# A change to a kernel

A Trainium2 kernel in raw Bass. Each change is traced through the code before it is run; then its result is given, and at the end why.

## The inputs

The reference program's inputs, by name, type and shape:

~~~text
x: float32 [4, 256, 128]
ctx_1024: float32 [4, 512, 128]
L0_attn_Wq: float32 [128, 128]
L0_attn_bq: float32 [128]
L0_attn_Wk: float32 [128, 128]
L0_attn_bk: float32 [128]
L0_attn_Wv: float32 [128, 128]
L0_attn_bv: float32 [128]
L0_attn_Wo: float32 [128, 128]
L0_attn_bo: float32 [128]
L0_xattn_Wq: float32 [128, 128]
L0_xattn_bq: float32 [128]
L0_xattn_Wk: float32 [128, 128]
L0_xattn_bk: float32 [128]
L0_xattn_Wv: float32 [128, 128]
L0_xattn_bv: float32 [128]
L0_ffn_Wr: float32 [8, 128]
L0_ffn_br: float32 [8]
L0_ffn_W1: float32 [8, 512, 128]
L0_ffn_b1: float32 [8, 512]
L0_ffn_W2: float32 [8, 128, 512]
L0_ffn_b2: float32 [8, 128]
~~~

## The kernel

This version passes the check below. Parts that the changes do not touch are left out, as marked.

~~~python
from contextlib import ExitStack
import concourse.bass as bass
from concourse import mybir
F32 = mybir.dt.float32
BF16 = mybir.dt.bfloat16
I32 = mybir.dt.int32
U32 = mybir.dt.uint32
ALU = mybir.AluOpType
ACT = mybir.ActivationFunctionType
AX = mybir.AxisListType
P = 128
B, S, D = 4, 256, 128
NT = S // P
TILES = B * NT
H = 16
DK = D // H
SK = 512
KT = SK // P
E, FF = 8, 512
FC = FF // P
PARTS = 3
TERM = PARTS * PARTS * DK
MROW = 96
VW = 32
EPS = 1e-5
DECAY = 0.25
SHUT = -1e30
CEIL = 1e30
UNITS = [(0, 0, 4), (0, 4, 4), (1, 0, 8), (0, 8, 4), (0, 12, 4), (1, 8, 8)]
NU = len(UNITS)
KBUF = 3
EBUF = 7
def schedule():
    out = [("proj", 0, 0), ("proj", 1, 0), ("ctx", 0, 0), ("ctx", 1, 0)]
    out += [("max", 0, u) for u in range(NU)] + [("shift", 0, 0)]
    for b in range(B + 1):
        c = b - 1
        row = [("exp", b, 0), ("pv", c, 2), ("max", b + 1, 0), ("pv", c, 3), ("evac", c, 0), ("proj", b + 2, 0),
               ("exp", b, 1), ("turn", c, 0), ("max", b + 1, 1), ("back", c, 0),
               ("exp", b, 2), ("out", c, 0), ("max", b + 1, 2),
               ("exp", b, 3), ("x1t", c, 0), ("max", b + 1, 3), ("q2", c, 0),
               ("exp", b, 4), ("pv", b, 0), ("max", b + 1, 4), ("relu", c, 0),
               ("exp", b, 5), ("pv", b, 1), ("max", b + 1, 5), ("shift", b + 1, 0),
               ("cross", c, 0), ("ctx", b + 2, 0), ("x2t", c, 0), ("route", c, 0)]
        out += [p for p in row if 0 <= p[1] < B]
    return out
USES = {"proj": "mm", "ctx": "mm", "max": "s", "shift": "m", "exp": "s", "back": "m", "out": "m",
        "x1t": "m", "q2": "m", "relu": "s", "cross": "m", "x2t": "m", "route": "m"}
def slots(order):
    at = {"s": 0, "m": 0}
    out = {}
    for piece in order:
        for j, ring in enumerate(USES.get(piece[0], "")):
            out[(*piece, j)] = (at[ring] % 2, at[ring] // 2)
            at[ring] += 1
    return out, at
def decoder_kernel(nc, xtok, xT, ctxT, wts, cols, rows, w1T, w2T, b1c, b2r, out):
    order = schedule()
    place, used = slots(order)
    WQ, WK, WV, WO, XQ, XK, XV, WR = range(8)
    BQ, BK, XBQ, XBK = range(4)
    BV, BO, XBV, BR = range(4)
    parts_dram = nc.dram_tensor("parts_dram", [B, PARTS, 2, D, S], BF16, kind="Internal").ap()
    with ExitStack() as ctx:
        def sb(name, shape, dt=F32):
            return ctx.enter_context(nc.sbuf_tensor(name, shape, dt))
        def psum(name, cols_):
            return ctx.enter_context(nc.psum_tensor(name, [P, cols_], F32))
        def sem(name):
            return ctx.enter_context(nc.semaphore(name))
# ... lines 71 to 74 left out
        x_sb = sb("x_sb", [P, TILES, D])
        ctxT_sb = sb("ctxT_sb", [P, B * SK])
        w1_sb = sb("w1_sb", [P, E, FF])
        w2_sb = sb("w2_sb", [P, E, FC, D])
        b1_sb = sb("b1_sb", [P, E * FC])
        b2_sb = sb("b2_sb", [1, E, D])
        def W(i):
            return w_sb[:, i * D:(i + 1) * D] if i < WR else w_sb[:, WR * D:WR * D + E]
        def R(i):
            return rows_sb[:, i * D:(i + 1) * D] if i < BR else rows_sb[:, BR * D:BR * D + E]
        ident = sb("ident", [P, P])
        identb = sb("identb", [P, P], BF16)
        ones_row = sb("ones_row", [1, P])
        maskb = sb("maskb", [P, 4, P], BF16)
        delta = sb("delta", [P, S], I32)
        deltaf = sb("deltaf", [P, S])
        decay = sb("decay", [P, S])
        mhalf = sb("mhalf", [P, 16])
        rank8 = sb("rank8", [P, E])
        rank8i = sb("rank8i", [P, E], I32)
        bqs = sb("bqs", [P, 1])
        qk32 = sb("qk32", [P, 2, 2 * S])
# ... lines 97 to 99 left out
        kx = sb("kx", [P, KBUF, H, S], BF16)
# ... lines 101 to 103 left out
        es = sb("es", [P, EBUF, 1024])
# ... lines 105 to 108 left out
        xb = x_sb
        z = sb("z", [P, NT, D])
        stats = sb("stats", [P, NT, 6])
        mv = sb("mv", [P, NT, 2])
        rstd = sb("rstd", [P, NT])
        var = sb("var", [P, NT])
        stats4 = sb("stats4", [P, 4, 6])
        mv4 = sb("mv4", [P, 4, 2])
        var4 = sb("var4", [P, 4])
        rstd4 = sb("rstd4", [P, 4])
        x1 = sb("x1", [P, TILES, D])
# ... lines 120 to 124 left out
        x2 = sb("x2", [P, TILES, D])
        x2T = sb("x2T", [P, B * S])
        lg = sb("lg", [P, NT, E])
        lgmax = sb("lgmax", [P, NT])
        hot = sb("hot", [P, TILES, E])
        hT = es[:, 0:4, :].rearrange("p (i a) (b n) -> p i (a b) n", i=2, b=2)
        acc = x1
        yout = x_sb
        ps_s = [psum(f"ps_s{i}", 1024) for i in range(2)]
        ps_m = [psum(f"ps_m{i}", 512) for i in range(2)]
        ps_o = psum("ps_o", 1024)
        s_full = [sem(f"s_full{i}") for i in range(2)]
        s_free = [sem(f"s_free{i}") for i in range(2)]
        m_full = [sem(f"m_full{i}") for i in range(2)]
        m_free = [sem(f"m_free{i}") for i in range(2)]
        ring = {"s": (ps_s, s_full, s_free), "m": (ps_m, m_full, m_free)}
        ld_w = sem("ld_w")
        ld_rows = sem("ld_rows")
        ld_x0 = sem("ld_x0")
        ld_xT = sem("ld_xT")
        ld_x = sem("ld_x")
        ld_ctx = sem("ld_ctx")
        ld_ffn = sem("ld_ffn")
# ... lines 148 to 151 left out
        consts = sem("consts")
        zeroed = sem("zeroed")
        xb_ready = sem("xb_ready")
        decay_ready = sem("decay_ready")
        dve = sem("dve")
        var_ready = sem("var_ready")
        rstd_ready = sem("rstd_ready")
# ... lines 159 to 168 left out
        x2_ready = sem("x2_ready")
        hot_ready = sem("hot_ready")
        y_out = sem("y_out")
        done = sem("done")
        block = ctx.enter_context(nc.Block())
        def filled(eng, name, piece, j=0):
            slot, n = place[(*piece, j)]
            eng.wait_ge(ring[name][1][slot], n + 1)
            return ring[name][0][slot], ring[name][2][slot]
        def taken(eng, name, piece, j=0):
            slot, n = place[(*piece, j)]
            eng.wait_ge(ring[name][2][slot], n + 1)
        def vacant(pe, name, piece, j=0):
            slot, n = place[(*piece, j)]
            if n:
                pe.wait_ge(ring[name][2][slot], n)
            return ring[name][0][slot], ring[name][1][slot]
        @block.sync
        def _(sp):
            sp.dma_start(w_sb[:, 0:3 * D], wts[:, 0:3 * D]).then_inc(ld_x0, 16)
            sp.dma_start(xT_sb[:, 0:S], xT[:, 0:S]).then_inc(ld_x0, 16)
            sp.dma_start(cols_sb[:, :], cols).then_inc(ld_x0, 16)
            sp.dma_start(xT_sb[:, S:], xT[:, S:]).then_inc(ld_xT, 16)
            sp.dma_start(w_sb[:, 3 * D:], wts[:, 3 * D:]).then_inc(ld_w, 16)
            sp.dma_start(ctxT_sb[:, :], ctxT).then_inc(ld_ctx, 16)
            sp.dma_start(x_sb[:, :, :], xtok.rearrange("(n p) d -> p n d", p=P)).then_inc(ld_x, 16)
            for kind, b, _i in order:
                if kind == "proj":
                    sp.wait_ge(parts_ready, b + 1)
                    sp.dma_start(parts_dram[b].rearrange("i w p t -> p i w t"),
                                 parts[:, b % 2, :, :].rearrange("p i (w t) -> p i w t", w=2)).then_inc(stored[b], 16)
                    sp.wait_ge(stored[b], 16)
                    sp.wait_ge(zeroed, min(2 * b + 2, B + KBUF))
                    if b >= KBUF:
                        filled(sp, "s", ("exp", b - KBUF, NU - 1))
                    for i in range(PARTS):
                        for j in range(PARTS):
                            at = (PARTS * i + j) * DK
                            sp.dma_start(qx[at:at + DK, b % KBUF, :, :],
                                         parts_dram[b, i, 0].rearrange("(h d) t -> d h t", d=DK)).then_inc(spread[b], 16)
                            sp.dma_start(kx[at:at + DK, b % KBUF, :, :],
                                         parts_dram[b, j, 1].rearrange("(h d) t -> d h t", d=DK)).then_inc(spread[b], 16)
                    if b == 1:
                        sp.dma_start(w1_sb[:, :, :], w1T.rearrange("p (e f) -> p e f", e=E)).then_inc(ld_ffn, 16)
                        sp.dma_start(w2_sb[:, :, :, :],
                                     w2T.rearrange("p (e c d) -> p e c d", e=E, c=FC)).then_inc(ld_ffn, 16)
                        sp.dma_start(b1_sb[:, :], b1c).then_inc(ld_ffn, 16)
                        sp.dma_start(b2_sb[:, :, :], b2r.rearrange("(a e) d -> a e d", a=1)).then_inc(ld_ffn, 16)
                if kind == "shift":
                    taken(sp, "m", ("shift", b, 0))
                    for i in range(2):
                        sp.dma_start(qx[MROW + i:MROW + i + 1, b % KBUF, :, :].rearrange("o h (t q) -> o (h t) q", t=NT),
                                     mshift[:, b % 2, i, :]).then_inc(shifted[b], 16)
            for n in range(TILES):
                sp.wait_ge(y_out, n + 1)
                sp.dma_start(out[n * P:(n + 1) * P, :], yout[:, n, :]).then_inc(done, 16)
            sp.wait_ge(done, 16 * TILES)
        @block.gpsimd
        def _(pool):
            pool.dma_start(rows_sb[:, :], rows.partition_broadcast(P)).then_inc(ld_rows, 16)
            count = {}
            def own(ins, signal=pool_done):
                count[signal.name] = count.get(signal.name, 0) + 1
                ins.then_inc(signal, 1)
                pool.wait_ge(signal, count[signal.name])
            own(pool.memset(ident[:, :], 0.0))
            own(pool.memset(ones_row[:, :], 1.0))
# ... lines 236 to 241 left out
            for b in range(KBUF):
                own(pool.memset(qx[64:P, b, :, :].bitcast(U32), 0), zeroed)
                own(pool.memset(kx[64:P, b, :, :].bitcast(U32), 0))
                own(pool.memset(kx[MROW:MROW + 2, b, :, :], 1.0), zeroed)
                if b == 0:
                    own(pool.iota(delta[:, :], pattern=[[1, S]], base=0, channel_multiplier=-1))
                    own(pool.tensor_copy(deltaf[:, :], delta[:, :]))
                    own(pool.tensor_scalar(deltaf[:, :], deltaf[:, :], 1.0, None, ALU.max))
                    own(pool.memset(decay[:, :], -DECAY))
                    own(pool.tensor_tensor(decay[:, :], deltaf[:, :], decay[:, :], ALU.pow))
                    own(pool.affine_select(out=decay[:, :], in_=decay[:, :], compare_op=ALU.is_ge, fill=0.0, base=0,
                                           pattern=[[1, S]], channel_multiplier=-1), decay_ready)
                    own(pool.memset(mhalf[:, :], -0.5))
                    own(pool.iota(rank8i[:, :], pattern=[[-1, E]], base=E, channel_multiplier=0))
                    own(pool.tensor_copy(rank8[:, :], rank8i[:, :]), consts)
                    pool.wait_ge(ld_x, 16)
                    pool.wait_ge(ld_rows, 16)
                    own(pool.tensor_tensor(xb[:, :, :], x_sb[:, :, :],
                                           R(BO).unsqueeze(1).to_broadcast([P, TILES, D]), ALU.add), xb_ready)
            norms = 0
            for kind, b, u in order:
# ... lines 263 to 265 left out
                if kind in ("out", "cross"):
                    norms += 1
                    pool.wait_ge(var_ready, norms)
                    own(pool.tensor_tensor(rstd[:, :], var[:, :], mhalf[:, 0:NT], ALU.pow), rstd_ready)
            for _ in range(2):
                norms += 1
                pool.wait_ge(var_ready, norms)
                own(pool.tensor_tensor(rstd4[:, :], var4[:, :], mhalf[:, 0:4], ALU.pow), rstd_ready)
        @block.scalar
        def _(act):
            act.wait_ge(ld_x0, 48)
            act.activation(bqs[:, :], cols_sb[:, BQ:BQ + 1], ACT.Copy, scale=float(DK) ** -0.5).then_inc(qk_ready, 1)
            act.wait_ge(qk_ready, 1)
            n_sc = 0
            for piece in order:
# ... lines 281 to 322 left out
                if kind == "relu":
                    at, free = filled(act, "s", piece)
                    act.activation(sc2[:, :, :], at[:, :].rearrange("p (k q) -> p k q", k=KT), ACT.Relu).then_inc(free, 1)
                if kind == "x2t":
                    at, free = filled(act, "m", piece)
                    act.activation(x2T[:, b * S:(b + 1) * S], at[:, 0:S], ACT.Copy).then_inc(free, 1)
            act.wait_ge(ld_ffn, 64)
            s_at = used["s"]
            for half in range(2):
                for e in range(E):
                    i = half * E + e
                    for c in range(0, FC, 2):
                        k = s_at
                        s_at += 1
                        act.wait_ge(s_full[k % 2], k // 2 + 1)
                        if i >= 2 and c == 0:
                            m = used["m"] + i - 2
                            act.wait_ge(m_full[m % 2], m // 2 + 1)
                        for cc in range(2):
                            ins = act.activation(hT[:, i % 2, c + cc, :], ps_s[k % 2][:, cc * 512:(cc + 1) * 512], ACT.Relu,
                                                 bias=b1_sb[:, e * FC + c + cc:e * FC + c + cc + 1])
                        ins.then_inc(s_free[k % 2], 1)
        @block.tensor
        def _(pe):
            pe.wait_ge(ld_x0, 48)
            for piece in order:
# ... lines 349 to 458 left out
                if kind == "cross":
# ... lines 460 to 462 left out
                    for t in range(NT):
                        for k in range(KT):
                            mm = pe.matmul(at[:, t * D:(t + 1) * D], sc2[:, k, t * P:(t + 1) * P], v2[:, b % KBUF, k, :],
                                           start=(k == 0), stop=(k == KT - 1))
                    mm.then_inc(full, 1)
                if kind == "x2t":
                    pe.wait_ge(x2_ready, b + 1)
                    at, full = vacant(pe, "m", piece)
                    for t in range(NT):
                        mm = pe.transpose(at[:, t * P:(t + 1) * P], x2[:, b * NT + t, :], ident[:, :])
                    mm.then_inc(full, 1)
                if kind == "route":
                    taken(pe, "m", ("x2t", b, 0))
                    at, full = vacant(pe, "m", piece)
                    for t in range(NT):
                        mm = pe.matmul(at[:, t * E:(t + 1) * E], x2T[:, b * S + t * P:b * S + (t + 1) * P], W(WR),
                                       start=True, stop=True)
                    mm.then_inc(full, 1)
            pe.wait_ge(ld_ffn, 64)
            s_at, m_at = used["s"], used["m"]
            for half in range(2):
                for e in range(E):
                    i = half * E + e
                    for c in range(0, FC, 2):
                        k = s_at
                        s_at += 1
                        pe.wait_ge(s_free[k % 2], k // 2)
                        for cc in range(2):
                            mm = pe.matmul(ps_s[k % 2][:, cc * 512:(cc + 1) * 512], w1_sb[:, e, (c + cc) * P:(c + cc + 1) * P],
                                           x2T[:, half * 512:(half + 1) * 512], start=True, stop=True)
                        mm.then_inc(s_full[k % 2], 1)
                    k = m_at
                    m_at += 1
                    pe.wait_ge(m_free[k % 2], k // 2)
                    for q in (1, 2):
                        pe.wait_ge(s_free[(s_at - q) % 2], (s_at - q) // 2 + 1)
                    for t in range(4):
                        pe.matmul(ps_m[k % 2][:, t * D:(t + 1) * D], ones_row[:, :], b2_sb[:, e, :], start=True, stop=False)
                        for c in range(FC):
                            mm = pe.matmul(ps_m[k % 2][:, t * D:(t + 1) * D], hT[:, i % 2, c, t * P:(t + 1) * P],
                                           w2_sb[:, e, c, :], start=False, stop=(c == FC - 1))
                    mm.then_inc(m_full[k % 2], 1)
        @block.vector
        def _(v):
            link = [0]
            def own(ins):
                link[0] += 1
                ins.then_inc(dve, 1)
                v.wait_ge(dve, link[0])
            norms = [0]
            def layer_norm(dst, ready):
                for t in range(NT):
                    ins = v.bn_stats(stats[:, t, :], z[:, t, :])
                own(ins)
                for t in range(NT):
                    ins = v.bn_aggr(mv[:, t, :], stats[:, t, :])
                own(ins)
                norms[0] += 1
                v.tensor_scalar(var[:, :], mv[:, :, 1], EPS, None, ALU.add).then_inc(var_ready, 1)
                v.wait_ge(rstd_ready, norms[0])
                for t in range(NT):
                    ins = v.tensor_scalar(dst[:, t, :], z[:, t, :], mv[:, t, 0:1], rstd[:, t:t + 1],
                                          ALU.subtract, ALU.mult)
                ins.then_inc(ready, 1)
            v.memset(vx[:, :, :, :, :].rearrange("p b t h w -> p (b t h) w")[:, :, DK + 1:VW], 0.0)
            v.memset(vx[:, :, :, :, :].rearrange("p b t h w -> p (b t h) w")[:, :, DK:DK + 1], 1.0)
            v.wait_ge(consts, 2)
            for piece in order:
# ... lines 531 to 567 left out
                if kind == "shift":
                    mt, free = filled(v, "m", piece)
                    v.wait_ge(mhi_ready, b + 1)
                    v.scalar_tensor_tensor(out=mshift[:, b % 2, 1, :], in0=mt[0:2 * H, 0:P], scalar=-1.0,
                                           in1=mshift[:, b % 2, 0, :], op0=ALU.mult, op1=ALU.subtract).then_inc(free, 1)
                if kind == "exp":
                    taken(v, "s", piece)
                    if b == 0:
                        v.wait_ge(decay_ready, 1)
# ... lines 577 to 579 left out
                    v.scalar_tensor_tensor(out=e, in0=e, scalar=CEIL, in1=decay[:, 0:qs].unsqueeze(1).to_broadcast([P, nh, qs]),
                                           op0=ALU.min, op1=ALU.mult).then_inc(p_ready, 1)
                if kind == "turn":
                    v.wait_ge(turned, b + 1)
# ... lines 584 to 606 left out
                if kind == "cross":
                    y, free = filled(v, "m", piece)
                    v.wait_ge(x1_ready, b + 1)
                    ins = v.tensor_tensor(z[:, :, :], y[:, 0:NT * D].rearrange("p (t d) -> p t d", t=NT),
                                          x1[:, b * NT:(b + 1) * NT, :], ALU.add)
                    ins.then_inc(free, 1)
                    taken(v, "m", piece)
                    layer_norm(x2[:, b * NT:(b + 1) * NT, :], x2_ready)
                if kind == "route":
                    at, free = filled(v, "m", piece)
                    hb = hot[:, b * NT:(b + 1) * NT, :]
                    if b:
                        v.wait_ge(hot_ready, b)
                    v.tensor_tensor(lg[:, :, :], at[:, 0:NT * E].rearrange("p (t e) -> p t e", t=NT),
                                    R(BR).unsqueeze(1).to_broadcast([P, NT, E]), ALU.add).then_inc(free, 1)
                    taken(v, "m", piece)
                    own(v.tensor_reduce(lgmax[:, :], lg[:, :, :], AX.X, ALU.max))
# ... lines 624 to 626 left out
                    v.tensor_tensor(hb, lg[:, :, :], lgmax[:, :].unsqueeze(2).to_broadcast([P, NT, E]),
                                    ALU.is_equal).then_inc(hot_ready, 1)
            v.wait_ge(hot_ready, B)
            v.wait_ge(x2_ready, B)
            m_at = used["m"]
            for half in range(2):
                for e in range(E):
                    k = m_at
                    m_at += 1
                    v.wait_ge(m_full[k % 2], k // 2 + 1)
                    for t in range(4):
                        n = half * 4 + t
                        src = x2 if e == 0 else acc
                        ins = v.scalar_tensor_tensor(out=acc[:, n, :], in0=ps_m[k % 2][:, t * D:(t + 1) * D],
                                                     scalar=hot[:, n, e:e + 1], in1=src[:, n, :], op0=ALU.mult, op1=ALU.add)
                    ins.then_inc(m_free[k % 2], 1)
                    v.wait_ge(m_free[k % 2], k // 2 + 1)
                for t in range(4):
                    own(v.bn_stats(stats4[:, t, :], acc[:, half * 4 + t, :]))
                    own(v.bn_aggr(mv4[:, t, :], stats4[:, t, :]))
                norms[0] += 1
                v.tensor_scalar(var4[:, :], mv4[:, :, 1], EPS, None, ALU.add).then_inc(var_ready, 1)
                v.wait_ge(rstd_ready, norms[0])
                for t in range(4):
                    n = half * 4 + t
                    v.tensor_scalar(yout[:, n, :], acc[:, n, :], mv4[:, t, 0:1], rstd4[:, t:t + 1],
                                    ALU.subtract, ALU.mult).then_inc(y_out, 1)
def max_unit(u):
    return (0, 8 * u, 8) if u < 2 else (1, 4 * (u - 2), 4)
def where(kt, h):
    for k, (t, h0, n) in enumerate(UNITS):
        if t == kt and h0 <= h < h0 + n:
            return k, (h - h0) * (S - kt * P)
def kernel(**inputs):
# ... lines 661 to 664 left out
    arrays = {
# ... lines 666 to 675 left out
        "b2r": a["L0_ffn_b2"],
# ... lines 677 to 679 left out
    for name, v in arrays.items():
        arrays[name] = np.ascontiguousarray(v)
        args.append(nc.dram_tensor(name, v.shape, mybir.dt.from_np(v.dtype), kind="ExternalInput").ap())
    args.append(nc.dram_tensor("out", (B * S, D), F32, kind="ExternalOutput").ap())
# ... lines 684 to 687 left out
~~~

## The check

Each version is built for the chip and then run in the instruction-level simulator with its race detector on. The run must end, and the outputs must be finite and agree with the reference within bounds. A version can fail by a data race, a semaphore race, a deadlock, NaN or inf, wrong values, a read of memory that it has not written, or a refusal by the build. The simulator fills memory that was never written with NaN and refuses most reads of bytes that still belong to an earlier tile.

## Change 1, to the kernel above

~~~diff
--- before.py
+++ after.py
@@ -24,6 +24,14 @@
 VW = 32
 EPS = 1e-5
 DECAY = 0.25
+CAP = B * S
+ROWS = E * CAP + P
+XW = D + 4
+NOBODY = 1 << 20
+FT = (B * S - E) // P + E
+FTP = 16
+WBUF, XBUF = 3, 4
+ONES2 = 0x3F803F80
 SHUT = -1e30
 CEIL = 1e30
 UNITS = [(0, 0, 4), (0, 4, 4), (1, 0, 8), (0, 8, 4), (0, 12, 4), (1, 8, 8)]
@@ -41,11 +49,17 @@
                ("exp", b, 3), ("x1t", c, 0), ("max", b + 1, 3), ("q2", c, 0),
                ("exp", b, 4), ("pv", b, 0), ("max", b + 1, 4), ("relu", c, 0),
                ("exp", b, 5), ("pv", b, 1), ("max", b + 1, 5), ("shift", b + 1, 0),
-               ("cross", c, 0), ("ctx", b + 2, 0), ("x2t", c, 0), ("route", c, 0)]
+               ("cross", c, 0), ("ctx", b + 2, 0), ("x2t", c, 0), ("route", c, 0), ("rank", c, 0)]
         out += [p for p in row if 0 <= p[1] < B]
     return out
+def expert_schedule():
+    out = [("gather", 0, 0), ("gather", 1, 0), ("up", 0, 0)]
+    for i in range(1, FT + 1):
+        out += [("gather", i + 1, 0), ("up", i, 0), ("down", i - 1, 0)]
+    return [p for p in out if p[1] < FT]
 USES = {"proj": "mm", "ctx": "mm", "max": "s", "shift": "m", "exp": "s", "back": "m", "out": "m",
-        "x1t": "m", "q2": "m", "relu": "s", "cross": "m", "x2t": "m", "route": "m"}
+        "x1t": "m", "q2": "m", "relu": "s", "cross": "m", "x2t": "m", "route": "m", "rank": "m",
+        "gather": "m", "up": "s", "down": "m"}
 def slots(order):
     at = {"s": 0, "m": 0}
     out = {}
@@ -53,14 +67,15 @@
         for j, ring in enumerate(USES.get(piece[0], "")):
             out[(*piece, j)] = (at[ring] % 2, at[ring] // 2)
             at[ring] += 1
-    return out, at
-def decoder_kernel(nc, xtok, xT, ctxT, wts, cols, rows, w1T, w2T, b1c, b2r, out):
-    order = schedule()
-    place, used = slots(order)
+    return out
+def decoder_kernel(nc, xtok, xT, ctxT, wts, cols, rows, w1T, w2T, b1c, b2r, tables, out):
+    order, tiles = schedule(), expert_schedule()
+    place = slots(order + tiles)
     WQ, WK, WV, WO, XQ, XK, XV, WR = range(8)
     BQ, BK, XBQ, XBK = range(4)
     BV, BO, XBV, BR = range(4)
     parts_dram = nc.dram_tensor("parts_dram", [B, PARTS, 2, D, S], BF16, kind="Internal").ap()
+    sorted_dram = nc.dram_tensor("sorted_dram", [ROWS, XW], F32, kind="Internal").ap()
     with ExitStack() as ctx:
         def sb(name, shape, dt=F32):
             return ctx.enter_context(nc.sbuf_tensor(name, shape, dt))
@@ -77,22 +92,26 @@
         w1_sb = sb("w1_sb", [P, E, FF])
         w2_sb = sb("w2_sb", [P, E, FC, D])
         b1_sb = sb("b1_sb", [P, E * FC])
-        b2_sb = sb("b2_sb", [1, E, D])
+        b2_sb = sb("b2_sb", [P, E, D])
+        tab_sb = sb("tab_sb", [P, NTAB])
         def W(i):
             return w_sb[:, i * D:(i + 1) * D] if i < WR else w_sb[:, WR * D:WR * D + E]
         def R(i):
             return rows_sb[:, i * D:(i + 1) * D] if i < BR else rows_sb[:, BR * D:BR * D + E]
         ident = sb("ident", [P, P])
         identb = sb("identb", [P, P], BF16)
-        ones_row = sb("ones_row", [1, P])
         maskb = sb("maskb", [P, 4, P], BF16)
-        delta = sb("delta", [P, S], I32)
-        deltaf = sb("deltaf", [P, S])
-        decay = sb("decay", [P, S])
+        before = sb("before", [P, P], BF16)
+        onesb = sb("onesb", [P, P], BF16)
+        blank = sb("blank", [P, XW])
         mhalf = sb("mhalf", [P, 16])
-        rank8 = sb("rank8", [P, E])
-        rank8i = sb("rank8i", [P, E], I32)
         bqs = sb("bqs", [P, 1])
+        decay = tab_sb[:, 0:S]
+        rank8 = tab_sb[:, S:S + E]
+        region = tab_sb[:, S + E:S + 2 * E]
+        fills = tab_sb[0:1, S + 2 * E:S + 3 * E]
+        lower = tab_sb[0:1, S + 3 * E:S + 3 * E + E * E].rearrange("p (a b) -> p a b", a=E)
+        number = tab_sb[0:1, S + 3 * E + E * E:S + 3 * E + E * E + FTP * E].rearrange("p (i e) -> p i e", e=E)
         qk32 = sb("qk32", [P, 2, 2 * S])
         rest = sb("rest", [P, 2, 2 * S])
         parts = sb("parts", [P, 2, PARTS, 2 * S], BF16)
@@ -122,14 +141,37 @@
         k2T = sb("k2T", [P, KBUF, SK])
         v2 = sb("v2", [P, KBUF, KT, D])
         sc2 = sb("sc2", [P, KT, S])
-        x2 = sb("x2", [P, TILES, D])
-        x2T = sb("x2T", [P, B * S])
+        x2 = sb("x2", [P, TILES, XW])
+        x2T = sb("x2T", [P, S])
         lg = sb("lg", [P, NT, E])
         lgmax = sb("lgmax", [P, NT])
-        hot = sb("hot", [P, TILES, E])
-        hT = es[:, 0:4, :].rearrange("p (i a) (b n) -> p i (a b) n", i=2, b=2)
-        acc = x1
-        yout = x_sb
+        hot = sb("hot", [P, NT, E])
+        hotb = sb("hotb", [P, TILES, E], BF16)
+        prior = sb("prior", [P, TILES + 1, E], BF16)
+        slotf = sb("slotf", [P, NT])
+        slot32 = sb("slot32", [P, TILES], I32)
+        total = sb("total", [1, E])
+        more = sb("more", [1, E, E])
+        ntile = sb("ntile", [1, E])
+        ends = sb("ends", [1, E])
+        past = sb("past", [1, FTP, E])
+        past2 = sb("past2", [1, FTP, E])
+        texp = sb("texp", [1, FTP])
+        tfirst = sb("tfirst", [1, FTP])
+        trow32 = sb("trow32", [1, FTP], I32)
+        texp32 = sb("texp32", [1, FTP], I32)
+        room = es[:, :, :].rearrange("p k n -> p (k n)")
+        w1_t = [room[:, k * 512:(k + 1) * 512] for k in range(WBUF)]
+        w2_t = [room[:, (WBUF + k) * 512:(WBUF + k + 1) * 512] for k in range(WBUF)]
+        hT = [room[:, (2 * WBUF + k) * 512:(2 * WBUF + k + 1) * 512] for k in range(2)]
+        at = (2 * WBUF + 2) * 512
+        xt = [room[:, at + k * XW:at + (k + 1) * XW] for k in range(XBUF)]
+        at += XBUF * XW
+        xsT = [room[:, at + k * P:at + (k + 1) * P] for k in range(2)]
+        at += 2 * P
+        yo = [room[:, at + k * P:at + (k + 1) * P] for k in range(2)]
+        at += 2 * P
+        zt = room[:, at:at + D]
         ps_s = [psum(f"ps_s{i}", 1024) for i in range(2)]
         ps_m = [psum(f"ps_m{i}", 512) for i in range(2)]
         ps_o = psum("ps_o", 1024)
@@ -152,7 +194,6 @@
         consts = sem("consts")
         zeroed = sem("zeroed")
         xb_ready = sem("xb_ready")
-        decay_ready = sem("decay_ready")
         dve = sem("dve")
         var_ready = sem("var_ready")
         rstd_ready = sem("rstd_ready")
@@ -168,6 +209,17 @@
         x1_ready = sem("x1_ready")
         x2_ready = sem("x2_ready")
         hot_ready = sem("hot_ready")
+        ranked = sem("ranked")
+        blanked = sem("blanked")
+        blank_ready = sem("blank_ready")
+        placed = sem("placed")
+        table_ready = sem("table_ready")
+        ld_b2 = sem("ld_b2")
+        ld_tab = sem("ld_tab")
+        xt_full = [sem(f"xt_full{i}") for i in range(XBUF)]
+        w_copied = sem("w_copied")
+        yo_ready = sem("yo_ready")
+        zt_ready = sem("zt_ready")
         y_out = sem("y_out")
         done = sem("done")
         block = ctx.enter_context(nc.Block())
@@ -188,6 +240,7 @@
             sp.dma_start(w_sb[:, 0:3 * D], wts[:, 0:3 * D]).then_inc(ld_x0, 16)
             sp.dma_start(xT_sb[:, 0:S], xT[:, 0:S]).then_inc(ld_x0, 16)
             sp.dma_start(cols_sb[:, :], cols).then_inc(ld_x0, 16)
+            sp.dma_start(tab_sb[:, :], tables).then_inc(ld_tab, 16)
             sp.dma_start(xT_sb[:, S:], xT[:, S:]).then_inc(ld_xT, 16)
             sp.dma_start(w_sb[:, 3 * D:], wts[:, 3 * D:]).then_inc(ld_w, 16)
             sp.dma_start(ctxT_sb[:, :], ctxT).then_inc(ld_ctx, 16)
@@ -213,16 +266,26 @@
                         sp.dma_start(w2_sb[:, :, :, :],
                                      w2T.rearrange("p (e c d) -> p e c d", e=E, c=FC)).then_inc(ld_ffn, 16)
                         sp.dma_start(b1_sb[:, :], b1c).then_inc(ld_ffn, 16)
-                        sp.dma_start(b2_sb[:, :, :], b2r.rearrange("(a e) d -> a e d", a=1)).then_inc(ld_ffn, 16)
+                    if b < 2:
+                        sp.wait_ge(blank_ready, 1)
+                        for q in range(5 * b, 5 * b + 5):
+                            k = ROWS // P // 5
+                            if q < 5:
+                                sp.dma_start(sorted_dram[q * k * P:(q + 1) * k * P, :].rearrange("(n p) w -> p n w", p=P),
+                                             blank[:, :].unsqueeze(1).to_broadcast([P, k, XW])).then_inc(blanked, 16)
                 if kind == "shift":
                     taken(sp, "m", ("shift", b, 0))
                     for i in range(2):
                         sp.dma_start(qx[MROW + i:MROW + i + 1, b % KBUF, :, :].rearrange("o h (t q) -> o (h t) q", t=NT),
                                      mshift[:, b % 2, i, :]).then_inc(shifted[b], 16)
-            for n in range(TILES):
-                sp.wait_ge(y_out, n + 1)
-                sp.dma_start(out[n * P:(n + 1) * P, :], yout[:, n, :]).then_inc(done, 16)
-            sp.wait_ge(done, 16 * TILES)
+            sp.wait_ge(table_ready, 2)
+            sp.wait_ge(placed, 16 * TILES)
+            for kind, i, _u in tiles:
+                if kind == "gather":
+                    row = sp.value_load(trow32[0:1, i:i + 1], min_val=0, max_val=E * CAP)
+                    if i >= XBUF:
+                        sp.wait_ge(done, 16 * (i - XBUF + 1))
+                    sp.dma_start(xt[i % XBUF], sorted_dram[bass.ds(row, P), :]).then_inc(xt_full[i % XBUF], 16)
         @block.gpsimd
         def _(pool):
             pool.dma_start(rows_sb[:, :], rows.partition_broadcast(P)).then_inc(ld_rows, 16)
@@ -231,8 +294,8 @@
                 count[signal.name] = count.get(signal.name, 0) + 1
                 ins.then_inc(signal, 1)
                 pool.wait_ge(signal, count[signal.name])
+            pool.dma_start(b2_sb[:, :, :].rearrange("p e d -> p (e d)"), b2r.partition_broadcast(P)).then_inc(ld_b2, 16)
             own(pool.memset(ident[:, :], 0.0))
-            own(pool.memset(ones_row[:, :], 1.0))
             own(pool.memset(maskb[:, :, :], 0.0))
             own(pool.affine_select(out=ident[:, :], in_=ident[:, :], compare_op=ALU.not_equal, fill=1.0, base=0,
                                    pattern=[[-1, P]], channel_multiplier=1))
@@ -242,22 +305,20 @@
             for b in range(KBUF):
                 own(pool.memset(qx[64:P, b, :, :].bitcast(U32), 0), zeroed)
                 own(pool.memset(kx[64:P, b, :, :].bitcast(U32), 0))
-                own(pool.memset(kx[MROW:MROW + 2, b, :, :], 1.0), zeroed)
-                if b == 0:
-                    own(pool.iota(delta[:, :], pattern=[[1, S]], base=0, channel_multiplier=-1))
-                    own(pool.tensor_copy(deltaf[:, :], delta[:, :]))
-                    own(pool.tensor_scalar(deltaf[:, :], deltaf[:, :], 1.0, None, ALU.max))
-                    own(pool.memset(decay[:, :], -DECAY))
-                    own(pool.tensor_tensor(decay[:, :], deltaf[:, :], decay[:, :], ALU.pow))
-                    own(pool.affine_select(out=decay[:, :], in_=decay[:, :], compare_op=ALU.is_ge, fill=0.0, base=0,
-                                           pattern=[[1, S]], channel_multiplier=-1), decay_ready)
-                    own(pool.memset(mhalf[:, :], -0.5))
-                    own(pool.iota(rank8i[:, :], pattern=[[-1, E]], base=E, channel_multiplier=0))
-                    own(pool.tensor_copy(rank8[:, :], rank8i[:, :]), consts)
-                    pool.wait_ge(ld_x, 16)
-                    pool.wait_ge(ld_rows, 16)
-                    own(pool.tensor_tensor(xb[:, :, :], x_sb[:, :, :],
-                                           R(BO).unsqueeze(1).to_broadcast([P, TILES, D]), ALU.add), xb_ready)
+                own(pool.memset(kx[MROW:MROW + 2, b, :, :].bitcast(U32), ONES2), zeroed)
+            pool.wait_ge(ld_x, 16)
+            pool.wait_ge(ld_rows, 16)
+            own(pool.tensor_tensor(xb[:, :, :], x_sb[:, :, :],
+                                   R(BO).unsqueeze(1).to_broadcast([P, TILES, D]), ALU.add), xb_ready)
+            own(pool.memset(blank[:, :], 0.0))
+            own(pool.memset(blank[:, D:D + 1].bitcast(I32), NOBODY), blank_ready)
+            own(pool.memset(mhalf[:, :], -0.5))
+            own(pool.memset(x2[:, :, D:XW], 0.0))
+            own(pool.iota(x2[:, :, D].bitcast(I32), pattern=[[P, TILES]], base=0, channel_multiplier=1))
+            own(pool.memset(onesb[:, :], 1.0))
+            own(pool.memset(prior[:, 0, :], 0.0))
+            own(pool.affine_select(out=before[:, :], in_=onesb[:, :], compare_op=ALU.is_gt, fill=0.0, base=0,
+                                   pattern=[[1, P]], channel_multiplier=-1), consts)
             norms = 0
             for kind, b, u in order:
                 if kind == "exp" and u == NU - 1 and b + KBUF < B:
@@ -267,10 +328,23 @@
                     norms += 1
                     pool.wait_ge(var_ready, norms)
                     own(pool.tensor_tensor(rstd[:, :], var[:, :], mhalf[:, 0:NT], ALU.pow), rstd_ready)
-            for _ in range(2):
-                norms += 1
-                pool.wait_ge(var_ready, norms)
-                own(pool.tensor_tensor(rstd4[:, :], var4[:, :], mhalf[:, 0:4], ALU.pow), rstd_ready)
+                if kind == "rank":
+                    if b == 0:
+                        pool.wait_ge(blanked, 16 * 5)
+                    pool.wait_ge(ranked, b + 1)
+                    for n in range(b * NT, (b + 1) * NT):
+                        pool.indirect_dma_start(out=sorted_dram, out_offset=bass.IndirectOffsetOnAxis(ap=slot32[:, n:n + 1], axis=0),
+                                                in_=x2[:, n, :], in_offset=None).then_inc(placed, 16)
+            for kind, i, _u in tiles:
+                if kind == "down":
+                    norms += 1
+                    pool.wait_ge(var_ready, norms)
+                    own(pool.tensor_tensor(rstd[:, 0:1], var[:, 0:1], mhalf[:, 0:1], ALU.pow), rstd_ready)
+                    pool.wait_ge(yo_ready, i + 1)
+                    pool.indirect_dma_start(out=out, out_offset=bass.IndirectOffsetOnAxis(
+                        ap=xt[i % XBUF][:, D:D + 1].bitcast(I32), axis=0), in_=yo[i % 2], in_offset=None,
+                        bounds_check=B * S - 1, oob_is_err=False).then_inc(done, 16)
+            pool.wait_ge(done, 16 * FT)
         @block.scalar
         def _(act):
             act.wait_ge(ld_x0, 48)
@@ -325,23 +399,25 @@
                     act.activation(sc2[:, :, :], at[:, :].rearrange("p (k q) -> p k q", k=KT), ACT.Relu).then_inc(free, 1)
                 if kind == "x2t":
                     at, free = filled(act, "m", piece)
-                    act.activation(x2T[:, b * S:(b + 1) * S], at[:, 0:S], ACT.Copy).then_inc(free, 1)
-            act.wait_ge(ld_ffn, 64)
-            s_at = used["s"]
-            for half in range(2):
-                for e in range(E):
-                    i = half * E + e
-                    for c in range(0, FC, 2):
-                        k = s_at
-                        s_at += 1
-                        act.wait_ge(s_full[k % 2], k // 2 + 1)
-                        if i >= 2 and c == 0:
-                            m = used["m"] + i - 2
-                            act.wait_ge(m_full[m % 2], m // 2 + 1)
-                        for cc in range(2):
-                            ins = act.activation(hT[:, i % 2, c + cc, :], ps_s[k % 2][:, cc * 512:(cc + 1) * 512], ACT.Relu,
-                                                 bias=b1_sb[:, e * FC + c + cc:e * FC + c + cc + 1])
-                        ins.then_inc(s_free[k % 2], 1)
+                    act.activation(x2T[:, :], at[:, 0:S], ACT.Copy).then_inc(free, 1)
+            act.wait_ge(ld_ffn, 48)
+            act.wait_ge(table_ready, 2)
+            for piece in tiles:
+                kind, i, _u = piece
+                if kind == "gather":
+                    at, free = filled(act, "m", piece)
+                    if i >= 2:
+                        filled(act, "s", ("up", i - 2, 0))
+                    act.activation(xsT[i % 2], at[:, 0:P], ACT.Copy).then_inc(free, 1)
+                if kind == "up":
+                    e = act.value_load(texp32[0:1, i:i + 1], min_val=0, max_val=E - 1)
+                    at, free = filled(act, "s", piece)
+                    if i >= 2:
+                        filled(act, "m", ("down", i - 2, 0))
+                    for c in range(FC):
+                        ins = act.activation(hT[i % 2][:, c * P:(c + 1) * P], at[:, c * P:(c + 1) * P], ACT.Relu,
+                                             bias=b1_sb[:, bass.ds(e * FC + c, 1)])
+                    ins.then_inc(free, 1)
         @block.tensor
         def _(pe):
             pe.wait_ge(ld_x0, 48)
@@ -469,39 +545,48 @@
                     pe.wait_ge(x2_ready, b + 1)
                     at, full = vacant(pe, "m", piece)
                     for t in range(NT):
-                        mm = pe.transpose(at[:, t * P:(t + 1) * P], x2[:, b * NT + t, :], ident[:, :])
+                        mm = pe.transpose(at[:, t * P:(t + 1) * P], x2[:, b * NT + t, 0:D], ident[:, :])
                     mm.then_inc(full, 1)
                 if kind == "route":
                     taken(pe, "m", ("x2t", b, 0))
                     at, full = vacant(pe, "m", piece)
                     for t in range(NT):
-                        mm = pe.matmul(at[:, t * E:(t + 1) * E], x2T[:, b * S + t * P:b * S + (t + 1) * P], W(WR),
+                        mm = pe.matmul(at[:, t * E:(t + 1) * E], x2T[:, t * P:(t + 1) * P], W(WR),
                                        start=True, stop=True)
                     mm.then_inc(full, 1)
-            pe.wait_ge(ld_ffn, 64)
-            s_at, m_at = used["s"], used["m"]
-            for half in range(2):
-                for e in range(E):
-                    i = half * E + e
-                    for c in range(0, FC, 2):
-                        k = s_at
-                        s_at += 1
-                        pe.wait_ge(s_free[k % 2], k // 2)
-                        for cc in range(2):
-                            mm = pe.matmul(ps_s[k % 2][:, cc * 512:(cc + 1) * 512], w1_sb[:, e, (c + cc) * P:(c + cc + 1) * P],
-                                           x2T[:, half * 512:(half + 1) * 512], start=True, stop=True)
-                        mm.then_inc(s_full[k % 2], 1)
-                    k = m_at
-                    m_at += 1
-                    pe.wait_ge(m_free[k % 2], k // 2)
-                    for q in (1, 2):
-                        pe.wait_ge(s_free[(s_at - q) % 2], (s_at - q) // 2 + 1)
-                    for t in range(4):
-                        pe.matmul(ps_m[k % 2][:, t * D:(t + 1) * D], ones_row[:, :], b2_sb[:, e, :], start=True, stop=False)
-                        for c in range(FC):
-                            mm = pe.matmul(ps_m[k % 2][:, t * D:(t + 1) * D], hT[:, i % 2, c, t * P:(t + 1) * P],
-                                           w2_sb[:, e, c, :], start=False, stop=(c == FC - 1))
-                    mm.then_inc(m_full[k % 2], 1)
+                if kind == "rank":
+                    pe.wait_ge(hot_ready, b + 1)
+                    if b == 0:
+                        pe.wait_ge(consts, 2)
+                    at, full = vacant(pe, "m", piece)
+                    for t in range(NT):
+                        n = b * NT + t
+                        pe.matmul(at[:, t * E:(t + 1) * E], before[:, :], hotb[:, n, :], start=True, stop=False)
+                        mm = pe.matmul(at[:, t * E:(t + 1) * E], onesb[:, :], prior[:, n, :], start=False, stop=True)
+                    if b == B - 1:
+                        mm = pe.matmul(at[:, NT * E:(NT + 1) * E], onesb[:, :], prior[:, TILES, :], start=True, stop=True)
+                    mm.then_inc(full, 1)
+            for piece in tiles:
+                kind, i, _u = piece
+                if kind == "gather":
+                    pe.wait_ge(xt_full[i % XBUF], 16 * (i // XBUF + 1))
+                    at, full = vacant(pe, "m", piece)
+                    pe.transpose(at[:, 0:P], xt[i % XBUF][:, 0:D], ident[:, :]).then_inc(full, 1)
+                if kind == "up":
+                    pe.wait_ge(w_copied, i + 1)
+                    taken(pe, "m", ("gather", i, 0))
+                    at, full = vacant(pe, "s", piece)
+                    for c in range(FC):
+                        mm = pe.matmul(at[:, c * P:(c + 1) * P], w1_t[i % WBUF][:, c * P:(c + 1) * P], xsT[i % 2],
+                                       start=True, stop=True)
+                    mm.then_inc(full, 1)
+                if kind == "down":
+                    taken(pe, "s", ("up", i, 0))
+                    at, full = vacant(pe, "m", piece)
+                    for c in range(FC):
+                        mm = pe.matmul(at[:, 0:D], hT[i % 2][:, c * P:(c + 1) * P], w2_t[i % WBUF][:, c * D:(c + 1) * D],
+                                       start=(c == 0), stop=(c == FC - 1))
+                    mm.then_inc(full, 1)
         @block.vector
         def _(v):
             link = [0]
@@ -526,7 +611,7 @@
                 ins.then_inc(ready, 1)
             v.memset(vx[:, :, :, :, :].rearrange("p b t h w -> p (b t h) w")[:, :, DK + 1:VW], 0.0)
             v.memset(vx[:, :, :, :, :].rearrange("p b t h w -> p (b t h) w")[:, :, DK:DK + 1], 1.0)
-            v.wait_ge(consts, 2)
+            v.wait_ge(ld_tab, 16)
             for piece in order:
                 kind, b, u = piece
                 if kind == "proj":
@@ -572,8 +657,6 @@
                                            in1=mshift[:, b % 2, 0, :], op0=ALU.mult, op1=ALU.subtract).then_inc(free, 1)
                 if kind == "exp":
                     taken(v, "s", piece)
-                    if b == 0:
-                        v.wait_ge(decay_ready, 1)
                     kt, h0, nh = UNITS[u]
                     qs = S - kt * P
                     e = es[:, (NU * b + u) % EBUF, :].rearrange("p (h q) -> p h q", h=nh)
@@ -611,10 +694,10 @@
                                           x1[:, b * NT:(b + 1) * NT, :], ALU.add)
                     ins.then_inc(free, 1)
                     taken(v, "m", piece)
-                    layer_norm(x2[:, b * NT:(b + 1) * NT, :], x2_ready)
+                    layer_norm(x2[:, b * NT:(b + 1) * NT, 0:D], x2_ready)
                 if kind == "route":
                     at, free = filled(v, "m", piece)
-                    hb = hot[:, b * NT:(b + 1) * NT, :]
+                    hb = hot[:, :, :]
                     if b:
                         v.wait_ge(hot_ready, b)
                     v.tensor_tensor(lg[:, :, :], at[:, 0:NT * E].rearrange("p (t e) -> p t e", t=NT),
@@ -624,33 +707,77 @@
                     own(v.tensor_tensor(hb, lg[:, :, :], lgmax[:, :].unsqueeze(2).to_broadcast([P, NT, E]), ALU.is_ge))
                     own(v.tensor_tensor(lg[:, :, :], hb, rank8[:, :].unsqueeze(1).to_broadcast([P, NT, E]), ALU.mult))
                     own(v.tensor_reduce(lgmax[:, :], lg[:, :, :], AX.X, ALU.max))
-                    v.tensor_tensor(hb, lg[:, :, :], lgmax[:, :].unsqueeze(2).to_broadcast([P, NT, E]),
-                                    ALU.is_equal).then_inc(hot_ready, 1)
-            v.wait_ge(hot_ready, B)
-            v.wait_ge(x2_ready, B)
-            m_at = used["m"]
-            for half in range(2):
-                for e in range(E):
-                    k = m_at
-                    m_at += 1
-                    v.wait_ge(m_full[k % 2], k // 2 + 1)
-                    for t in range(4):
-                        n = half * 4 + t
-                        src = x2 if e == 0 else acc
-                        ins = v.scalar_tensor_tensor(out=acc[:, n, :], in0=ps_m[k % 2][:, t * D:(t + 1) * D],
-                                                     scalar=hot[:, n, e:e + 1], in1=src[:, n, :], op0=ALU.mult, op1=ALU.add)
-                    ins.then_inc(m_free[k % 2], 1)
-                    v.wait_ge(m_free[k % 2], k // 2 + 1)
-                for t in range(4):
-                    own(v.bn_stats(stats4[:, t, :], acc[:, half * 4 + t, :]))
-                    own(v.bn_aggr(mv4[:, t, :], stats4[:, t, :]))
-                norms[0] += 1
-                v.tensor_scalar(var4[:, :], mv4[:, :, 1], EPS, None, ALU.add).then_inc(var_ready, 1)
-                v.wait_ge(rstd_ready, norms[0])
-                for t in range(4):
-                    n = half * 4 + t
-                    v.tensor_scalar(yout[:, n, :], acc[:, n, :], mv4[:, t, 0:1], rstd4[:, t:t + 1],
-                                    ALU.subtract, ALU.mult).then_inc(y_out, 1)
+                    own(v.tensor_tensor(hb, lg[:, :, :], lgmax[:, :].unsqueeze(2).to_broadcast([P, NT, E]),
+                                        ALU.is_equal))
+                    if b == 0:
+                        v.wait_ge(consts, 2)
+                    own(v.tensor_copy(hotb[:, b * NT:(b + 1) * NT, :], hb))
+                    for t in range(NT):
+                        n = b * NT + t
+                        ins = v.tensor_tensor(prior[:, n + 1, :], prior[:, n, :], hotb[:, n, :], ALU.add)
+                        if t == 0:
+                            own(ins)
+                    ins.then_inc(hot_ready, 1)
+                if kind == "rank":
+                    at, free = filled(v, "m", piece)
+                    own(v.tensor_tensor(lg[:, :, :], at[:, 0:NT * E].rearrange("p (t e) -> p t e", t=NT),
+                                        region.unsqueeze(1).to_broadcast([P, NT, E]), ALU.add))
+                    own(v.tensor_tensor(lg[:, :, :], lg[:, :, :], hot[:, :, :], ALU.mult))
+                    own(v.tensor_reduce(slotf[:, :], lg[:, :, :], AX.X, ALU.add))
+                    v.tensor_copy(slot32[:, b * NT:(b + 1) * NT], slotf[:, :]).then_inc(ranked, 1)
+                    v.tensor_copy(total[:, :], at[0:1, 0:E] if b < B - 1 else at[0:1, NT * E:(NT + 1) * E]).then_inc(free, 1)
+            taken(v, "m", ("rank", B - 1, 0))
+            own(v.tensor_tensor(more[:, :, :], total[:, :].unsqueeze(2).to_broadcast([1, E, E]),
+                                fills.unsqueeze(1).to_broadcast([1, E, E]), ALU.is_gt))
+            own(v.tensor_reduce(ntile[:, :], more[:, :, :], AX.X, ALU.add))
+            own(v.tensor_tensor(more[:, :, :], lower, ntile[:, :].unsqueeze(1).to_broadcast([1, E, E]), ALU.mult))
+            own(v.tensor_reduce(ends[:, :], more[:, :, :], AX.X, ALU.add))
+            own(v.tensor_tensor(past[:, :, :], ends[:, :].unsqueeze(1).to_broadcast([1, FTP, E]), number, ALU.is_le))
+            own(v.tensor_reduce(texp[:, :], past[:, :, :], AX.X, ALU.add))
+            own(v.tensor_tensor(past2[:, :, :], past[:, :, :], ntile[:, :].unsqueeze(1).to_broadcast([1, FTP, E]), ALU.mult))
+            own(v.tensor_reduce(tfirst[:, :], past2[:, :, :], AX.X, ALU.add))
+            v.tensor_scalar(texp32[:, :], texp[:, :], E - 1.0, None, ALU.min).then_inc(table_ready, 1)
+            own(v.scalar_tensor_tensor(out=tfirst[:, :], in0=texp[:, :], scalar=float(CAP // P), in1=tfirst[:, :],
+                                       op0=ALU.mult, op1=ALU.subtract))
+            own(v.tensor_tensor(tfirst[:, :], tfirst[:, :], number[:, :, 0], ALU.add))
+            v.tensor_scalar(trow32[:, :], tfirst[:, :], float(P), float(E * CAP), ALU.mult, ALU.min).then_inc(table_ready, 1)
+            v.wait_ge(table_ready, 2)
+            v.wait_ge(ld_ffn, 48)
+            v.wait_ge(ld_b2, 16)
+            expert = {}
+            for piece in tiles:
+                kind, i, _u = piece
+                if kind == "gather":
+                    e = expert[i] = v.value_load(texp32[0:1, i:i + 1], min_val=0, max_val=E - 1)
+                    if i >= WBUF:
+                        filled(v, "m", ("down", i - WBUF, 0))
+                    v.tensor_copy(w1_t[i % WBUF], w1_sb[:, bass.ds(e, 1), :].rearrange("p a f -> p (a f)"))
+                    v.tensor_copy(w2_t[i % WBUF], w2_sb[:, bass.ds(e, 1), :, :].rearrange("p a c d -> p (a c d)"))\
+                        .then_inc(w_copied, 1)
+                if kind == "down":
+                    at, free = filled(v, "m", piece)
+                    if i:
+                        v.wait_ge(yo_ready, i)
+                    own(v.tensor_tensor(zt, xt[i % XBUF][:, 0:D],
+                                        b2_sb[:, bass.ds(expert[i], 1), :].rearrange("p a d -> p (a d)"), ALU.add))
+                    v.tensor_tensor(zt, at[:, 0:D], zt, ALU.add).then_inc(free, 1)
+                    taken(v, "m", piece)
+                    own(v.bn_stats(stats[:, 0, :], zt))
+                    own(v.bn_aggr(mv[:, 0, :], stats[:, 0, :]))
+                    norms[0] += 1
+                    v.tensor_scalar(var[:, 0:1], mv[:, 0, 1:2], EPS, None, ALU.add).then_inc(var_ready, 1)
+                    v.wait_ge(rstd_ready, norms[0])
+                    if i >= 2:
+                        v.wait_ge(done, 16 * (i - 1))
+                    v.tensor_scalar(yo[i % 2], zt, mv[:, 0, 0:1], rstd[:, 0:1], ALU.subtract, ALU.mult).then_inc(yo_ready, 1)
+NTAB = S + 3 * E + E * E + FTP * E
+def shape_tables(np):
+    late = np.arange(S)[None, :] - np.arange(P)[:, None]
+    decay = np.where(late >= 0, np.maximum(late, 1).astype(np.float64) ** -DECAY, 0.0)
+    e = np.arange(E)
+    flat = [E - e, CAP * e, P * e, (e[None, :] <= e[:, None]).ravel(), np.repeat(np.arange(FTP), E)]
+    flat = np.concatenate(flat)
+    return np.concatenate([decay, np.broadcast_to(flat, (P, flat.size))], axis=1).astype(np.float32)
 def max_unit(u):
     return (0, 8 * u, 8) if u < 2 else (1, 4 * (u - 2), 4)
 def where(kt, h):
@@ -673,7 +800,8 @@
         "w1T": a["L0_ffn_W1"].transpose(2, 0, 1).reshape(D, E * FF),
         "w2T": a["L0_ffn_W2"].reshape(E, D, FC, P).transpose(3, 0, 2, 1).reshape(P, E * FC * D),
         "b1c": a["L0_ffn_b1"].reshape(E, FC, P).transpose(2, 0, 1).reshape(P, E * FC),
-        "b2r": a["L0_ffn_b2"],
+        "b2r": a["L0_ffn_b2"].reshape(E * D),
+        "tables": shape_tables(np),
     }
     nc = bacc.Bacc("TRN2", target_bir_lowering=False, num_devices=1)
     args = []
~~~

### Trace

1. The diff in order.
- Constants: CAP=1024, ROWS=8320, XW=132, FT=15, WBUF=3, XBUF=4.
- Schedules: `rank` after `route`; a tile schedule of `gather`, `up`, `down`; one slot map over both.
- Buffers: `sorted_dram`, `tab_sb`, `before`, `onesb`, `blank`; x2 rows grow to 132, x2T shrinks to S; small tables; views of `es`.
- Semaphores: `ranked`, `blanked`, `placed`, `table_ready`, `xt_full[4]`, `w_copied`, `yo_ready`. `done` is now counted by the output scatters.
- sync: blanks sorted_dram, then does register-addressed gathers. gpsimd: new constants, scatters into sorted_dram and `out`.
- scalar, tensor, vector: per-tile expert work, ranking matmuls, table arithmetic.
- Host: `tables`, and a flat b2r.

2. Blanking. ROWS//P is 65 and k is 13, so five DMAs cover 5*13*128 = 8320 rows. For b=1, q is 5..9 and issues nothing. Pool waits `blanked` at 80, the full total, before the first placement. `blank_ready` needs ld_x and ld_rows; ld_x is issued on sync before the loop and ld_rows on gpsimd at the start. No cycle arises.

3. Constants. Does the uint32 memset of 0x3F803F80 survive an fp32 immediate? The value has seven trailing zero bits in 30, hence 23 significant bits, so it is exact, and each half is bf16 1.0. `zeroed` still gets two per buffer: 6, and 7 with the one for b=3. `consts` reaches its last shown increment at `before`; its earlier increment lies in left-out lines. Decay and rank8 now come from tab_sb, behind `v.wait_ge(ld_tab, 16)`.

4. Ranking. `before[p][j]` is 1 for j > p, so the matmul counts earlier partitions. `onesb` times `prior[n]` adds earlier tiles. Counts in prior are at most 8, exact in bf16. PE waits `hot_ready` at b+1, after hotb (awaited) and the last prior. The second group's start=True in the bank clears bits, not data, and the first group is already complete. The Trainium skill's PSUM page says only bits are cleared, so columns 0..7 survive.

5. x2 and x2T. Pool writes columns 128..131 before consts; layer_norm writes 0..127. Is single x2T overwritten under route(b-1)? ACT waits for the m_full of x2t(b), issued on PE after route(b-1); matmuls complete in program order by the TensorE page. It closes.

6. Reused `hot`. Rank(b-1) reads it in an owned multiply before route(b) writes it. prior[2b], written by the previous route, is awaited by `v.wait_ge(hot_ready, b)`.

7. Tables. Flat order is rank8, region, fills, lower (64), number (128): 256+24+64+128 = 472 = NTAB. ntile is the ceiling of total/128, and ends its running sum. texp[i] counts ends <= i, and tfirst is that expert's first tile. Row = (8*texp - tfirst + i)*128. Past the last tile texp is 8, the row is at least 8192 and is clamped to 8192. Rows 8192..8319 exist and are blank. The largest tile count is 1016//128+8 = 15 = FT. Padding indices 1<<20 exceed the 1023 bound and are dropped with oob_is_err=False.

8. Aliases of es. Columns: 8*512 = 4096, plus 528, 256, 256 and 128 = 5264, below 7168. Vector's first copy follows the rank(3) m_full, which PE issues after all pv work. Sync waits `table_ready` at 2, after that too. No old reader remains.

9. Tile loop, liveness. gather 0,1, up 0; gather 2, up 1, down 0; gather 3, up 2, down 1; gather 4 needs scatter 0, which needs down 0, earlier on every queue. At the end, down 14 needs scatter 12. No cycle. w slots: copy i waits down i-3 full. hT and xsT wait down i-2 and up i-2. zt waits `yo_ready` at i. rstd: pool writes after var_ready, which vector sends after yo of the previous tile. These close.

10. Gather completion. Gathers 0..3 can be in flight together but each has its own xt_full. The next on a slot waits on `done`. So the slot reuse rests on `done`.

11. `done`. Pool per tile: wait var_ready, pow, `pool.wait_ge(yo_ready, i + 1)`, then scatter `.then_inc(done, 16)`, with no wait on the scatter until the final `16 * FT`. Vector: `if i >= 2: v.wait_ge(done, 16 * (i - 1))`. For i=0 and i=1 there is no done wait, so yo_ready reaches 1, then 2, and scatters 0 and 1 may both be in flight. At i=2 vector waits for done >= 16, meaning scatter 0, before it overwrites yo[0]. Can scatter 1 supply part of that 16? Nothing in the printed code orders scatter 1's increments after scatter 0's end: pool does not wait, and yo_ready 2 follows from arithmetic only.

12. Does the queue close it? The DMA page of the Trainium skill says each engine posts its own +1, and that with two in-flight DMAs on one semaphore a wait for 16·(k+1) may pass before DMA k has landed. SWDGE posts from all 16 engines. So 10 increments of scatter 0 and 6 of scatter 1 meet the wait while six engines may still read yo[0].

13. A middle trip: i=7. Vector waits 96, meaning scatters 0..5. Scatter 6 was released by yo_ready 7, behind done >= 80 only, so 5 and 6 overlap. Sync at gather 4 waits `16 * (4 - 4 + 1)` = 16, again with scatter 1 possibly in flight, and then overwrites xt[0], whose index column scatter 0 uses. Same defect, second consumer. The last trip, i=14, waits 208 while scatters 12 and 13 may overlap.

14. Other partial counts. `placed` is waited only at 128, `blanked` only at 80, ld_ffn only at 48 (three DMAs), and `xt_full` per slot. These totals are unambiguous. `done` alone is waited at intermediate values with several DMAs outstanding.

15. Placement scatters in one rank run unordered among themselves, but slots are unique per token, so destination rows differ. Output rows differ too. Whether a detector bounds an indirect write by its actual rows is not shown.

16. Space: roughly 6.7 KB goes (delta, deltaf, decay, ones_row, rank8 pair, most of x2T) and under 5 KB arrives, so it does not grow.

17. Weighing. Values, tables, shapes and waiting cycles trace clean. The defect met first is the wait for done >= 16 at i=2, which mixed increments of scatters 0 and 1 can satisfy; the overwrites of yo and xt follow from it. The forecast is a semaphore race. The remaining doubt is whether the check treats one gpsimd queue's scatters as completing in turn, in which case the rest would pass.

Verdict before the run: it fails with a semaphore race (chance of passing: 38 in 100).

### Result

The version failed with a semaphore race.

~~~text
SemaphoreRace: Pool (I-519) increments semaphore 161:done from 16 to 32 and is not ordered after SP (I-3533)'s wait for it >= 16, which can be met by Pool (I-512) (incremented it to 16) and also by this update: on hardware the wait may pass after either.
~~~

## Trying a fix

Steps 11 to 13 found it: Pool's I-512 and I-519 are scatters 0 and 1, SP's I-3533 is gather 4's wait for `done` >= 16. One repair is to keep one scatter in flight per semaphore; splitting `done` by `yo` slot gives that and mends the Vector wait too.

~~~diff
--- before.py
+++ after.py
@@ -222,5 +222,5 @@
         zt_ready = sem("zt_ready")
         y_out = sem("y_out")
-        done = sem("done")
+        done = [sem(f"done{i}") for i in range(2)]
         block = ctx.enter_context(nc.Block())
         def filled(eng, name, piece, j=0):
@@ -285,5 +285,5 @@
                     row = sp.value_load(trow32[0:1, i:i + 1], min_val=0, max_val=E * CAP)
                     if i >= XBUF:
-                        sp.wait_ge(done, 16 * (i - XBUF + 1))
+                        sp.wait_ge(done[(i - XBUF) % 2], 16 * ((i - XBUF) // 2 + 1))
                     sp.dma_start(xt[i % XBUF], sorted_dram[bass.ds(row, P), :]).then_inc(xt_full[i % XBUF], 16)
         @block.gpsimd
@@ -344,6 +344,7 @@
                     pool.indirect_dma_start(out=out, out_offset=bass.IndirectOffsetOnAxis(
                         ap=xt[i % XBUF][:, D:D + 1].bitcast(I32), axis=0), in_=yo[i % 2], in_offset=None,
-                        bounds_check=B * S - 1, oob_is_err=False).then_inc(done, 16)
-            pool.wait_ge(done, 16 * FT)
+                        bounds_check=B * S - 1, oob_is_err=False).then_inc(done[i % 2], 16)
+            for k in range(2):
+                pool.wait_ge(done[k], 16 * ((FT + 1 - k) // 2))
         @block.scalar
         def _(act):
@@ -769,5 +770,5 @@
                     v.wait_ge(rstd_ready, norms[0])
                     if i >= 2:
-                        v.wait_ge(done, 16 * (i - 1))
+                        v.wait_ge(done[i % 2], 16 * (i // 2))
                     v.tensor_scalar(yo[i % 2], zt, mv[:, 0, 0:1], rstd[:, 0:1], ALU.subtract, ALU.mult).then_inc(yo_ready, 1)
 NTAB = S + 3 * E + E * E + FTP * E
~~~

Scatter i follows `yo_ready` i+1, which follows Vector's full wait for scatter i-2 on the same semaphore. SP's wait for scatter i-4 is safe because scatter i-2's increments come after the counted ones. The final counts are 128 and 112. The patch adds one semaphore and no waiting cycle. The main risk is a second fault hidden behind this one, in the indirect accesses or in the left-out lines. Chance of passing: 84 in 100.

The patched version passed the check.

The pass confirms that the message is gone and that no second fault showed behind it in the simulator; the patched version was not run on a chip. The patch cures the fault: scatter i+2 on a `done` semaphore follows Vector's wait for scatter i. The scatters of the two `yo` slots may still overlap, so nothing is given up. Vector's wait is mended with SP's, though no run tested either hunk alone.

## Why change 1 failed

Scatter 1's update was ordered after neither. The Trainium skill's DMA page gives the mechanism: every SDMA engine posts its own +1, so two DMAs in flight on one semaphore mix their counts.

A chip could be exposed too: SP's wait could pass while scatter 0, whose index column lies in `xt[0]`, is still in flight. By the code, Vector's wait could likewise pass while scatter 0 still reads its data from `yo[0]`. No chip run shows it.

Before the change `done` was waited for only at its total, `16 * TILES`, which no partial mix of increments can meet.

The trace in hindsight. The forecast was right. Steps 11 to 13 decided it; step 13 names the reported wait, gather 4's. Step 17 is false in "The defect met first is the wait for done >= 16 at i=2": the message names SP's wait, and gather 4 precedes down 2 in the tile schedule. Vector's wait has the same defect by the code, but the message does not report it. The step is also false in that the overwrite of `xt` follows from Vector's wait: SP's own wait guards `xt`. The doubt about one gpsimd queue's scatters completing in turn is settled for this wait: the checker does not take the increments of scatters 0 and 1 on `done` as ordered. Step 3 left the first `consts` increment to left-out lines.

To carry over. Where several DMAs share one completion semaphore and a wait counts only some of them, check that the increments of every other DMA are ordered after that wait or after the increments that it counts.
